# A change to a kernel

A Trainium2 kernel in raw Bass for eight cores. Each change is traced through the code before it is run; then its result is given, and at the end why.

## The inputs

From the reference program:

~~~python
kernel_name = 'mk_sandwich_d1_jaxref_1024_da26eb'
def setup_inputs(seed: int = 0):
    np.random.seed(seed)
    _w = jnp.asarray
    def _L0_attn_setup():
        import jax, jax.numpy as jnp
        import numpy as np
        import math
        EMB = 1024
        HEADS = 16
        W_STD = 0.02
        key = jax.random.key(seed)
        kx, kk, kq, kv, ku = jax.random.split(key, 5)
        b, t, e = (2, 2048, EMB)
        x = jax.random.normal(kx, (b, t, e), dtype=jnp.float32)
        Wk = jax.random.normal(kk, (e, e), dtype=jnp.float32) * W_STD
        Wq = jax.random.normal(kq, (e, e), dtype=jnp.float32) * W_STD
        lim = 1.0 / math.sqrt(e)
        Wv = jax.random.uniform(kv, (e, e), dtype=jnp.float32, minval=-lim, maxval=lim)
        Wu = jax.random.uniform(ku, (e, e), dtype=jnp.float32, minval=-lim, maxval=lim)
        bu = jnp.zeros((e,), dtype=jnp.float32)
        return {'x': x, 'Wk': Wk, 'Wq': Wq, 'Wv': Wv, 'Wu': Wu, 'bu': bu}
    _L0_attn_in = _L0_attn_setup()
    def _L0_ffn_setup():
        import jax, jax.numpy as jnp
        import numpy as np
        R = 64
        key = jax.random.key(seed)
        k1, k2, k3 = jax.random.split(key, 3)
        B, S, D_IN, D_OUT = (8, 4096, 1024, 1024)
        x = jax.random.normal(k1, (B, S, D_IN), dtype=jnp.float32)
        weight = jax.random.normal(k2, (D_OUT, D_IN), dtype=jnp.float32) * (1.0 / np.sqrt(D_IN))
        disha = jax.random.normal(k3, (R, D_OUT), dtype=jnp.float32) * 0.01
        return {'x': x, 'weight': weight, 'disha': disha}
    _L0_ffn_in = _L0_ffn_setup()
    _d = {
        "L0_attn_x": _L0_attn_in["x"],
        "L0_attn_Wk": _L0_attn_in["Wk"],
        "L0_attn_Wq": _L0_attn_in["Wq"],
        "L0_attn_Wv": _L0_attn_in["Wv"],
        "L0_attn_Wu": _L0_attn_in["Wu"],
        "L0_attn_bu": _L0_attn_in["bu"],
        "L0_ffn_weight": _L0_ffn_in["weight"],
        "L0_ffn_disha": _L0_ffn_in["disha"],
    }
    _x0 = _d["L0_attn_x"]
    _d["L0_attn_x"] = jax.random.normal(jax.random.fold_in(jax.random.key(seed), 1), (16, 2048, 1024), dtype=_x0.dtype)
    del _x0
    return _d
~~~

## The kernel

This version passes the check below. Parts that the changes do not touch are left out, as marked.

~~~python
import contextlib
import numpy as np
import ml_dtypes
import concourse.bass as bass
import concourse.mybir as mybir
from concourse.bass_utils import run_bass_kernel_spmd
F32 = mybir.dt.float32
BF16 = mybir.dt.bfloat16
AF = mybir.ActivationFunctionType
ALU = mybir.AluOpType
NB = 2
T = 2048
D = 1024
NTC = 16
NDC = 8
NFC = 8
NW = 4
NUN = NB * NW * NFC
NST = 16
NG = NUN * NST
NGL = NG - NFC * NST
NIT = NB * NTC
QR = 10
EPS = 1e-5
SCALE = 0.125
class Chain:
    def __init__(self, eng, sem):
        self.eng, self.sem, self.n = eng, sem, 0
    def tick(self, inst):
        inst.then_inc(self.sem, 1)
        self.n += 1
    def wait(self):
        self.eng.wait_ge(self.sem, self.n)
class Timetable:
    def __init__(self):
        self.order = []
        self.at = {}
        self.fill = [[] for _ in range(NG)]
        self.head = [[] for _ in range(4)]
        self.tail = []
        self.done = {}
        self.ends = [-9, -9]
        self.due = []
        for n in range(NG // 8 - 1):
            if n % 2 or 8 * n >= NGL:
                self.due.append((8 * n + 10, [("A", n)]))
        for tc in range(NTC):
            self.due.append((self.ln_step(tc) + 12, [("L", tc, 0), ("L", tc, 1)]))
        self.due.sort()
        for c in range(4):
            self.head[c] = [("K", 0, 0, c)]
            if c < 2:
                self.head[c] += [("Q", 0, c, 0)]
            self.head[c] += [("V", 0, 0, 2 * c), ("V", 0, 0, 2 * c + 1)]
            for g in self.head[c]:
                self.enter(g)
        for b in range(NB):
            for w in range(NW):
                self.window(b, w)
        n0 = NIT - 2
# ... lines 61 to 65 left out
    def enter(self, g):
        self.at[g] = len(self.order)
        self.order.append(g)
    @staticmethod
    def step(s):
        if s < NGL:
            u, st = divmod(s, NST)
            return u, st // 8, st % 8
        sub, k = divmod(s - NGL, NST * NFC // 2)
        return NUN - NFC + k // 8, sub, k % 8
    @staticmethod
    def parts(g):
        if g[0] == "gap":
            return g[1]
        if g[0] == "K":
            return NDC - g[2]
        if g[0] == "Q":
            return g[3] + 1
        if g[0] == "A":
            return 2 if 8 * g[1] >= NGL else 4
        if g[0] in ("X", "L"):
            return 4
        return 16 if g[0] == "V" else 8
    @staticmethod
    def weight(g):
        return {"V": 0.5, "X": 0.28, "L": 0.28, "A": 0.28}.get(g[0], 1.0)
    def lay(self, groups, s0, s1):
        def attempt(rate):
            t, ends, due, out = float(s0), list(self.ends), list(self.due), []
            todo = list(groups)
            while todo or (due and due[0][0] < s1):
                if due and due[0][0] <= t:
                    now = due.pop(0)[1]
                elif todo:
                    now = [todo.pop(0)]
                else:
                    t = max(t, due[0][0])
                    continue
                for g in now:
                    if g[0] == "gap":
                        t += g[1]
                        continue
                    t = max(t, ends[-2] + 2)
                    n = self.parts(g)
                    took = max(n * self.weight(g) / rate, 1.0)
                    run = {}
                    for i in range(n):
                        run.setdefault(int(t + i * took / n), []).append(i)
                    out.append((g, run))
                    t += took
                    ends = [ends[-1], max(run)]
            return t, ends, due, out
        lo, hi = 0.5, 40.0
        for _ in range(30):
            mid = (lo + hi) / 2
            if attempt(mid)[0] > s1:
                lo = mid
            else:
                hi = mid
        _, self.ends, self.due, out = attempt(hi)
        for g, run in out:
            self.enter(g)
            for s, i in run.items():
                self.fill[s].append((g, i[0], i[-1] + 1))
            self.done[g] = max(run)
    @staticmethod
    def ln_step(tc):
        return NFC * NST * (1 + tc // 7) + 4 + 18 * (tc % 7)
    def window(self, b, w):
        wi = b * NW + w
        s0 = wi * NFC * NST
        y = [[("Y", (wi - 1) * 4 + t, h) for h in range(2)] for t in range(4)]
        x = [[("X", (wi - 1) * 4 + t, h) for h in range(2)] for t in range(4)]
        f = [[("F", (wi - 1) * 4 + t, h) for h in range(2)] for t in range(4)]
        if w == 0:
            late = [y[0], y[1] + x[0], f[0], y[2] + x[1], f[1], y[3] + x[2], f[2] + x[3],
                    [("gap", 2)] + f[3]]
            for fc in range(NFC):
                g = [("Q", b, 1, 0)] if b and fc == 0 else []
                if fc < 7:
                    g += [("K", b, fc + 1, q) for q in range(4)]
                    g += [("Q", b, 0, fc + 1), ("Q", b, 1, fc + 1)]
                p = fc // 2 + 1
                if p < 4:
                    g += [("V", b, p, 4 * (fc % 2) + i) for i in range(4)]
                if wi:
                    g += late[fc]
                lead = 5 if wi == 0 and fc == 0 else 0
                self.lay(g, s0 + fc * NST + lead, s0 + (fc + 1) * NST - 1)
        elif w < 3:
            q = [("Q", b, w + 1, fc) for fc in range(NFC)]
            self.due += [(s0 + 16 * fc - 15, [q[fc]]) for fc in range(2, NFC)]
            self.due.sort()
            self.lay([q[0], q[1]], s0, s0 + 14)
            gap = ("gap", 2)
            self.lay([*y[0], *y[1], gap, *x[0], gap, *f[0], *y[2], *x[1], gap, *f[1], *y[3], *x[2],
                      gap, *f[2], *x[3], gap, *f[3]], s0 + 15, s0 + 127)
        elif b + 1 < NB:
            gap = ("gap", 2)
            self.lay([], s0, s0 + 14)
            self.lay([*y[0], *y[1], *x[0], gap, *f[0], *y[2], *x[1], gap, *f[1], *y[3], *x[2], gap,
                      *f[2]], s0 + 15, s0 + 94)
            self.lay([*x[3]] + [("K", b + 1, 0, i) for i in range(4)] + [*f[3], ("Q", b + 1, 0, 0)]
                     + [("V", b + 1, 0, i) for i in range(8)], s0 + 94, s0 + 126)
        else:
            gap = ("gap", 2)
            n = NIT - 4
            self.lay([], s0, s0 + 14)
            yl, xl, fl = [[[(k, n + i, h) for h in range(2)] for i in range(2)] for k in "YXF"]
            self.lay([*y[0], *y[1], gap, *x[0], gap, *f[0], *y[2], *x[1], gap, *f[1], *y[3]],
                     s0 + 15, s0 + 73)
            self.lay([*x[2], gap, *f[2], *yl[0], *x[3], gap, *f[3], *yl[1], *xl[0], gap,
                      *fl[0], ("gap", 4), *xl[1], gap, *fl[1]], s0 + 74, s0 + 126)
    def services(self):
        self.dve = [[] for _ in range(NG + len(self.tail) + 1)]
        self.sp = [[] for _ in range(NG + len(self.tail) + 1)]
        self.pool = [[] for _ in range(NG + len(self.tail) + 1)]
        self.wq_order = [(b, w, fc) for b in range(NB) for w in (0, 2, 3) for fc in range(NFC)]
        chain = []
# ... lines 185 to 187 left out
        def put(s, it):
            self.sp[s].append(it)
        def drain(s, upto=None, most=1):
            while chain and (most > 0 or upto in chain):
# ... lines 192 to 200 left out
                elif it[0] == "Lc":
                    if it[1] + 1 < NTC:
                        put(s + 1, ("xl", it[1] + 1))
        def after(g, s):
            if g[0] == "V":
                self.dve[s].append(("ev", g))
                if g[3] == 7 and (g[2] + 2 < 4 or g[1] + 1 < NB):
                    nb, np_ = (g[1], g[2] + 2) if g[2] + 2 < 4 else (g[1] + 1, g[2] - 2)
                    self.pool[s].append(("wv", nb, np_))
            elif g[0] == "K":
                self.dve[s].append(("ev", g))
                if g[3] == 3:
                    nb, nf = (g[1], g[2] + 2) if g[2] + 2 < 8 else (g[1] + 1, g[2] - 6)
                    if nb < NB:
                        self.pool[s].append(("wk", nb, nf))
                        mask.append((s + 6, ("mk", nb, nf)))
            elif g[0] == "Q":
                self.dve[s].append(("ev", g))
                if g[2]:
                    i = self.wq_order.index((g[1], 0 if g[2] == 1 else g[2], g[3])) + 2
                    if i < len(self.wq_order):
                        self.pool[s].append(("wq", i))
                        mask.append((s + 6, ("mq", i)))
            elif g[0] == "Y":
                drain(s, ("Yc", g[1] - 1), 0)
                self.dve[s].append(("ev", g))
                chain.extend([("Ya", g[1])] if g[2] == 0 else
                             [(i, g[1]) for i in ("Yb", "Yc", "Yd", "Ye", "Yf")])
                if g[2] == 1:
                    if (g[1] + 2) // 4 == g[1] // 4 and g[1] + 2 < NIT - 2:
                        put(s + 1 if s < NG else s, ("ao", g[1] + 2))
            elif g[0] == "A":
                self.dve[s].append(("ev", g))
                u, sub, _ = self.step(8 * g[1])
                if not (8 * g[1] >= NGL and sub):
                    put(s + 1 if s < NG else s, ("ob", g[1]))
                if u % NFC == NFC - 1 and not (8 * g[1] >= NGL and sub):
                    n = u // NFC * 4 + (2 * sub if 8 * g[1] >= NGL else 0)
                    put(s + 3 if s < NG else s, ("ao", n))
                    put(s + 3 if s < NG else s, ("ao", n + 1))
            elif g[0] == "X":
                self.dve[s].append(("ev", g))
            elif g[0] == "L":
                self.dve[s].append(("ev", g))
                if g[2] == 1:
                    put(s + 1, ("ls", g[1]))
            else:
                drain(s, ("Fd", g[1] - 1), 0)
                self.dve[s].append(("ev", g))
                chain.extend([("Fa", g[1])] if g[2] == 0 else
                             [("Fb", g[1]), ("Fc", g[1]), ("Fd", g[1])])
        mask = [(0, ("mk", 0, 1)), (0, ("mq", 1)), (7, ("mk", 0, 2)), (7, ("mq", 2))]
        room = 0.0
        self.pool[0] = [("wk", 0, 2), ("wq", 2), ("wv", 0, 2)]
        for s in range(NG):
            u, st = divmod(s, NST)
            wi, fc = divmod(u, NFC)
            k = s - wi * NFC * NST
            if s >= NGL and st % 8 == 7:
                self.dve[s].append(("norm", s // 8))
            elif s < NGL and st == NST - 1:
                self.dve[s] += [("norm", 2 * u), ("norm", 2 * u + 1)]
            if 8 <= s < 72 and s % 4 == 0:
# ... lines 264 to 299 left out
def build_nc():
    tt = Timetable()
    nc = bass.Bass("TRN2", target_bir_lowering=False)
    x_d = nc.dram_tensor("x", [NB, T, D], F32, kind="ExternalInput").ap()
    w_d = {k: nc.dram_tensor(k, [D, D], F32, kind="ExternalInput").ap()
           for k in ("wk", "wq", "wu", "wf")}
    w_d["wv"] = nc.dram_tensor("wv", [512, 2048], F32, kind="ExternalInput").ap()
    bu_d = nc.dram_tensor("bu", [1, D], F32, kind="ExternalInput").ap()
    disha_d = nc.dram_tensor("disha", [64, D], F32, kind="ExternalInput").ap()
    mku_d = nc.dram_tensor("mku", [128, 128], BF16, kind="ExternalInput").ap()
    mkl_d = nc.dram_tensor("mkl", [128, 128], BF16, kind="ExternalInput").ap()
    ln_d = nc.dram_tensor("ln_b", [T, D], BF16).ap()
    o_d = nc.dram_tensor("o_b", [2, D, 512], BF16).ap()
    out_d = nc.dram_tensor("out", [NB, T, D], F32, kind="ExternalOutput").ap()
    es = contextlib.ExitStack()
    def sb(name, shape, dt):
        return es.enter_context(nc.sbuf_tensor(name, shape, dt))
    def pst(name, n):
        return es.enter_context(nc.psum_tensor(name, [128, n], F32))
    def sem(name):
        return es.enter_context(nc.semaphore(name))
    kfm = sb("kfm", [128, NFC * T], BF16)
    vp = sb("vp", [128, NTC * 16 * 65], BF16)
    lnxt = sb("lnxt", [128, NDC * T], BF16)
    qf = sb("qf", [128, QR * 512], BF16)
    wut = sb("wut", [128, NDC * D], BF16)
    wft = sb("wft", [128, NDC * D], BF16)
    wkb = [sb(f"wkb{j}", [128, D], BF16) for j in range(2)]
    wqb = [sb(f"wqb{j}", [128, D], BF16) for j in range(2)]
    wvb = [sb(f"wvb{j}", [128, NDC * 256], BF16) for j in range(2)]
    pt = [sb(f"pt{j}", [128, 1024], BF16) for j in range(4)]
    ob = [sb(f"ob{j}", [128, 512], BF16) for j in range(2)]
    aot = [sb(f"aot{j}", [128, D], BF16) for j in range(2)]
    xt = [sb(f"xt{j}", [128, D], F32) for j in range(3)]
    yt = sb("yt", [128, D], F32)
    xt.append(yt)
    obt = [sb(f"obt{j}", [128, 512], BF16) for j in range(2)]
    lnt = sb("lnt", [128, D], BF16)
    ft = sb("ft", [128, D], F32)
    lnb = [sb(f"lnb{j}", [128, D], BF16) for j in range(3)]
    lnx2 = sb("lnx2", [128, D], BF16)
# ... lines 341 to 346 left out
    def fam(pfx):
        t = sb(pfx, [128, 2 * 18], F32)
        return [dict(st=t[:, 18 * j:18 * j + 12], mv=t[:, 18 * j + 12:18 * j + 14],
                     mean=t[:, 18 * j + 12:18 * j + 13], var=t[:, 18 * j + 13:18 * j + 14],
                     rstd=t[:, 18 * j + 14:18 * j + 15], nb=t[:, 18 * j + 15:18 * j + 16],
                     ve=t[:, 18 * j + 16:18 * j + 17], nm=t[:, 18 * j + 17:18 * j + 18])
                for j in range(2)]
# ... lines 354 to 356 left out
    psF = [pst("psF0", 512), pst("psF1", 512)]
    lnp = [lnb[0], lnb[1], lnb[2], lnx2]
    d2 = aot[0]
    ld_mask, ld_bu, ld_disha = sem("ld_mask"), sem("ld_bu"), sem("ld_disha")
    ld_wk = [sem(f"ld_wk{j}") for j in range(2)]
    ld_wq = [sem(f"ld_wq{j}") for j in range(2)]
    ld_wv = [sem(f"ld_wv{j}") for j in range(2)]
    ld_wu, ld_wf = sem("ld_wu"), sem("ld_wf")
    m_wk, m_wq, d2_rdy, weff = sem("m_wk"), sem("m_wq"), sem("d2_rdy"), sem("weff")
    ld_x = [sem(f"ld_x{j}") for j in range(4)]
    ln1_st, ln1a, ln1b = sem("ln1_st"), sem("ln1a"), sem("ln1b")
    idn_v, tr_mm, tr_ev = sem("idn_v"), sem("tr_mm"), sem("tr_ev")
    st_ln = sem("st_ln")
    ln_ld1 = sem("ln_ld1")
    ones_v = sem("ones_v")
    s_mm, p_exp, av_mm, nrm = sem("s_mm"), sem("p_exp"), sem("av_mm"), sem("nrm")
    f_mm, f_ev = sem("f_mm"), sem("f_ev")
    st_ob = [sem(f"st_ob{j}") for j in range(2)]
# ... lines 375 to 382 left out
    def sync_program(e):
        def lnx_dst(tc):
            return lnxt[:].rearrange("p (dc t) -> p dc t", dc=NDC)[:, :, tc * 128:(tc + 1) * 128]
# ... lines 386 to 397 left out
        for s in range(NG + len(tt.tail) + 1):
            for it in tt.sp[s]:
                if it[0] == "ao":
# ... lines 401 to 404 left out
                    if n >= 2:
                        e.wait_ge(f_mm, tt.at[("Y", n - 2, 1)] + 1)
                    done = 64 * (wi + 1) if wi < NB * NW - 1 else 64 * (wi + 1 + t // 2)
                    e.wait_ge(st_ob[0], done)
# ... lines 409 to 412 left out
                elif it[0] == "ob":
# ... lines 414 to 417 left out
                    q0, nq = (2 * sub, 2) if 8 * n >= NGL else (0, 4)
                    e.wait_ge(f_ev, tt.at[("A", n)] + 1)
                    if fc == 0 and wi >= 2:
                        e.wait_ge(f_mm, tt.at[("Y", (wi - 2) * 4 + 3, 1)] + 1)
                    e.dma_start(o_d[wi % 2, fc * 128:(fc + 1) * 128, q0 * 128:(q0 + nq) * 128],
                                obt[k % 2][:, 0:nq * 128]).then_inc(st_ob[k % 2], 16)
# ... lines 424 to 428 left out
                elif it[0] == "ls":
                    tc = it[1]
                    e.wait_ge(f_ev, tt.at[("L", tc, 1)] + 1)
                    e.dma_start(ln_d[tc * 128:(tc + 1) * 128, :], lnt[:]).then_inc(st_ln, 16)
                elif it[0] == "xo":
                    n = it[1]
                    if n < 2:
                        e.wait_ge(ln1a, NTC)
                    else:
                        e.wait_ge(st_out[n % 2], 16 * (n // 2))
                    e.dma_start(xt[n % 2][:], x_d[n // NTC, (n % NTC) * 128:(n % NTC + 1) * 128, :]
                                ).then_inc(ld_x[n % 2], 16)
                elif it[0] == "xl":
                    tc = it[1]
                    if tc == 0:
                        e.wait_ge(ln1a, NTC)
                    else:
                        e.wait_ge(ln1b, tc)
                    e.dma_start(xt[2][:], x_d[1, tc * 128:(tc + 1) * 128, :]).then_inc(ld_x[2], 16)
                else:
                    tc = it[1]
                    e.wait_ge(st_ln, 16 * (tc + 1))
                    if tc == 0:
                        e.wait_ge(f_mm, tt.at[("Q", 0, 3, 7)] + 1)
                    e.dma_start(lnx_dst(tc), ln_d[tc * 128:(tc + 1) * 128, :]
                                .rearrange("p (dc t) -> p dc t", dc=NDC)).then_inc(ln_ld1, 16)
        for j in range(2):
            e.wait_ge(st_out[j], 16 * NIT // 2)
    def pe_program(e):
        def s_step(s):
# ... lines 459 to 461 left out
            if u == 0:
                e.wait_ge(f_ev, max(tt.at[("Q", 0, 0, 0)], tt.at[("K", 0, 0, s // 4)]) + 1)
            elif s % NST == 0 or (s >= NGL and sub == 0 and j == 0):
                e.wait_ge(f_ev, max(tt.at[("Q", b, w, fc)], tt.at[("K", b, fc, 3)]) + 1)
            if s >= 2:
                e.wait_ge(p_exp, s - 1)
# ... lines 468 to 476 left out
            for i in range(2):
# ... lines 478 to 481 left out
                m = e.matmul(ps[:, 512 + i * 256:512 + (i + 1) * 256], kfm[64:128, k0:k0 + 128],
                             qf[64:128, q0:q0 + 256], start=(i == 0), stop=True,
                             tile_position=(64, 0), skip_group_check=True)
            m.then_inc(s_mm, 1)
        def av_unit(s):
            u, kc = divmod(s, NST)
            b, w, fc = u // 32, (u // 8) % 4, u % 8
            p = pt[s % 4]
            if s == 0:
                e.wait_ge(ones_v, 1)
            if u == 0:
                e.wait_ge(f_ev, tt.at[("V", 0, 0, kc // 2)] + 1)
            elif kc == 0 and w == 0 and fc % 2 == 0:
                e.wait_ge(f_ev, tt.at[("V", b, fc // 2, 7)] + 1)
            e.wait_ge(p_exp, s + 1)
            for h in range(2):
                if kc == 0 and u:
                    e.wait_ge(nrm, 2 * u - 1 + h)
                v0 = (kc * 16 + fc * 2 + h) * 65
                for qb in range(4):
                    m = e.matmul(psO[h][:, qb * 66:qb * 66 + 65],
                                 p[:, h * 512 + qb * 128:h * 512 + (qb + 1) * 128],
                                 vp[:, v0:v0 + 65], start=(kc == 0 and qb == 0),
                                 stop=(kc == NTC - 1), skip_group_check=True)
            m.then_inc(av_mm, 1)
        def av_step(s):
            if s < NGL:
# ... lines 509 to 517 left out
            for i in range(2):
                kc = 2 * j + i
                for h in range(2):
                    for qb in range(2):
                        v0 = (kc * 16 + fc * 2 + h) * 65
                        c0 = (h * 2 + qb) * 66
                        m = e.matmul(ps[:, c0:c0 + 65],
# ... lines 525 to 528 left out
                                     skip_group_check=True)
            m.then_inc(av_mm, 1)
        def ln_wait(b, c):
            if b == 0:
                e.wait_ge(tr_ev, 8 * (c + 1))
            else:
                e.wait_ge(ln_ld1, 64 * (c + 1))
        def group(g, lo, hi):
            gi = tt.at[g]
            ps = psF[gi % 2]
            if lo == 0 and gi >= 2:
                e.wait_ge(f_ev, gi - 1)
            if g[0] == "K":
                _, b, fc, q = g
                if lo == 0:
                    e.wait_ge(m_wk, b * NFC + fc + 1)
                    if fc == 0:
                        ln_wait(b, q)
                for i in range(lo, hi):
                    dc = fc + i
# ... lines 549 to 551 left out
            elif g[0] == "Q":
                _, b, w, fc = g
                qi = tt.wq_order.index((b, 0 if w == 1 else w, fc))
                if lo == 0:
                    e.wait_ge(m_wq, qi + 1)
                    if fc == 0 and w < 2:
                        ln_wait(b, w)
                for i in range(lo, hi):
                    m = e.matmul(ps[:, :], wqb[qi % 2][:, i * 128:(i + 1) * 128],
                                 lnxt[:, i * T + w * 512:i * T + (w + 1) * 512],
                                 start=(i == 0), stop=(i == fc))
            elif g[0] == "V":
                _, b, p, tp = g
                if lo == 0:
                    e.wait_ge(ld_wv[p % 2], 16 * (b * 2 + p // 2 + 1))
                    if p == 0:
                        ln_wait(b, tp // 2)
                for i in range(lo, hi):
                    k, dc = divmod(i, NDC)
                    t0 = dc * T + (2 * tp + k) * 128
                    m = e.matmul(ps[:, k * 256:(k + 1) * 256], lnxt[:, t0:t0 + 128],
                                 wvb[p % 2][:, dc * 256:(dc + 1) * 256],
                                 start=(i == 0), stop=(dc == NDC - 1), skip_group_check=True)
            elif g[0] == "A":
                n = g[1]
                u, sub, _ = tt.step(8 * n)
                q0 = 2 * sub if 8 * n >= NGL else 0
                e.wait_ge(nrm, n + 1)
                for i in range(lo, hi):
                    m = e.matmul(ps[:, i * 128:(i + 1) * 128],
                                 ob[u % 2][:, (q0 + i) * 128:(q0 + i + 1) * 128], idn[:],
                                 start=(i == 0), stop=True, skip_group_check=True)
            elif g[0] in ("X", "L"):
# ... lines 585 to 588 left out
                for i in range(lo, hi):
                    dc = 4 * half + i
                    m = e.matmul(ps[:, i * 128:(i + 1) * 128], src[:, dc * 128:(dc + 1) * 128],
                                 idn[:], start=(i == 0), stop=True, skip_group_check=True)
            elif g[0] == "Y":
                _, n, half = g
                src, q0 = aot[n % 2], 0
                if n >= NIT - 2:
                    src, q0 = wvb[0], (n % 2) * D
                    if lo == 0:
                        e.wait_ge(f_ev, tt.at[("A", NG // 8 - 1)] + 1)
                elif lo == 0:
                    e.wait_ge(ld_ao[n % 2], 16 * (n // 2 + 1))
                    e.wait_ge(ld_wu, 128)
                for i in range(lo, hi):
                    m = e.matmul(ps[:, :], src[:, q0 + i * 128:q0 + (i + 1) * 128],
                                 wut[:, i * D + half * 512:i * D + (half + 1) * 512],
                                 start=(i == 0), stop=(i == NDC - 1))
            else:
                _, n, half = g
                if lo == 0:
                    e.wait_ge(f_ev, tt.at[("X", n, 1)] + 1)
                    e.wait_ge(weff, 8)
                for i in range(lo, hi):
# ... lines 613 to 615 left out
            if hi == tt.parts(g):
                m.then_inc(f_mm, 1)
        def turn(tc):
            for h in range(2):
# ... lines 620 to 634 left out
        for i, g in enumerate(first):
# ... lines 636 to 638 left out
            if i in (4, 8):
                s_step(i // 2 - 2)
                s_step(i // 2 - 1)
        e.wait_ge(tr_ev, 2 * NTC)
        def paired(s):
            return s // (NFC * NST) % NW == 0
        def fill(s):
            for g, lo, hi in tt.fill[s]:
                group(g, lo, hi)
# ... lines 648 to 692 left out
    def act_program(e):
        def normalise(tc):
            e.wait_ge(ln1_st, tc + 1)
            if tc >= 4:
                e.wait_ge(tr_mm, 2 * (tc - 3))
            f = fam1[tc % 2]
            e.activation(lnp[tc % 4][:], xt[tc % 4][:], AF.Identity, bias=f["nb"],
                         scale=f["rstd"]).then_inc(ln1a, 1)
        def turned(tc):
            for h in range(2):
                e.wait_ge(tr_mm, 2 * tc + h + 1)
                dst = lnxt[:].rearrange("p (dc t) -> p dc t", dc=NDC)
                e.activation(dst[:, 4 * h:4 * h + 4, tc * 128:(tc + 1) * 128],
                             psO[h][:, :].rearrange("p (dc t) -> p dc t", dc=4), AF.Copy
                             ).then_inc(tr_ev, 1)
        def exp(s):
            e.wait_ge(s_mm, s + 1)
            if s >= 4:
                e.wait_ge(av_mm, s - 3)
            e.activation(pt[s % 4][:, :], psS[s % 2][:, :], AF.Exp, scale=SCALE
                         ).then_inc(p_exp, 1)
# ... lines 714 to 728 left out
    def dve_program(e):
        own = Chain(e, dve_own)
        def stats(f, src):
            e.bn_stats(f["st"][:, 0:6], src[:, 0:512])
            own.tick(e.bn_stats(f["st"][:, 6:12], src[:, 512:1024]))
        def moments(f):
            own.wait()
            own.tick(e.bn_aggr(f["mv"], f["st"]))
            own.wait()
            e.tensor_scalar(f["ve"], f["var"], EPS, None, ALU.add).then_inc(v_rdy, 1)
        def evict(g):
            gi = tt.at[g]
            ps = psF[gi % 2]
            e.wait_ge(f_mm, gi + 1)
            if g[0] == "K":
                _, b, fc, q = g
                if b:
                    e.wait_ge(s_mm, ((b * NW - 1) * NFC + fc + 1) * NST)
                op = e.tensor_copy(kfm[:, fc * T + q * 512:fc * T + (q + 1) * 512], ps[:, :])
            elif g[0] == "Q":
                _, b, w, fc = g
                u = (b * NW + w) * NFC + fc
                if u >= QR:
                    e.wait_ge(s_mm, (u - QR + 1) * NST)
                op = e.tensor_copy(qf[:, (u % QR) * 512:(u % QR + 1) * 512], ps[:, :])
            elif g[0] == "V":
                _, b, p, tp = g
                if b:
                    e.wait_ge(av_mm, ((b * NW - 1) * NFC + 2 * p + 2) * NST)
                op = e.tensor_copy(
                    vp[:].rearrange("p (tc g c) -> p tc g c", tc=NTC, g=16)
                    [:, 2 * tp:2 * tp + 2, 4 * p:4 * p + 4, 0:64],
                    ps[:, :].rearrange("p (tc g c) -> p tc g c", tc=2, g=4))
            elif g[0] == "A":
                k = a_order.index(g[1])
                w = 128 * tt.parts(g)
                u, sub, _ = tt.step(8 * g[1])
                if 8 * g[1] >= NGL and sub:
                    fc = u % NFC
                    op = e.tensor_copy(wvb[0][:].rearrange("p (t c) -> p t c", t=2)
                                       [:, :, fc * 128:(fc + 1) * 128],
                                       ps[:, 0:w].rearrange("p (t c) -> p t c", t=2))
                else:
                    if k >= 2:
                        e.wait_ge(st_ob[k % 2], 16 * (k // 2))
                    op = e.tensor_copy(obt[k % 2][:, 0:w], ps[:, 0:w])
            elif g[0] == "X":
                _, n, h = g
                if n and h == 0:
                    e.wait_ge(f_mm, tt.at[("F", n - 1, 1)] + 1)
                elif n == 0 and h == 0:
                    e.wait_ge(tr_mm, 2 * NTC)
                op = e.tensor_copy(lnx2[:, h * 512:(h + 1) * 512], ps[:, :])
            elif g[0] == "L":
# ... lines 783 to 786 left out
            elif g[0] == "Y":
# ... lines 788 to 790 left out
                elif h == 0:
                    e.wait_ge(ln1a, NTC)
                op = e.tensor_tensor(yt[:, h * 512:(h + 1) * 512], ps[:, :],
                                     bub[:, h * 512:(h + 1) * 512], ALU.add)
            else:
# ... lines 796 to 798 left out
                op = e.tensor_copy(ft[:, h * 512:(h + 1) * 512], ps[:, :])
            op.then_inc(f_ev, 1)
        def norm(n):
            u, sub, _ = tt.step(8 * n)
            ps, j = psO[n % 2], n % 2
            if 8 * n < NGL:
                o3 = ps[:, 0:264].rearrange("p (qb c) -> p qb c", qb=4)
                e.wait_ge(av_mm, (u + 1) * NST)
                own.tick(e.reciprocal(rct[j][:], o3[:, :, 64]))
                own.wait()
                if u >= 2 and j == 0:
                    e.wait_ge(f_mm, tt.at[("A", 2 * (u - 2) + 1)] + 1)
                e.tensor_tensor(ob[u % 2][:].rearrange("p (qb h s) -> p qb h s", qb=4, h=2)
                                [:, :, j, :], o3[:, :, 0:64],
# ... lines 813 to 815 left out
            o4 = ps[:, 0:264].rearrange("p (h qb c) -> p h qb c", h=2, qb=2)
            e.wait_ge(av_mm, (n + 1) * 8)
            own.tick(e.reciprocal(rct[j][:].rearrange("p (h qb) -> p h qb", h=2),
                                  o4[:, :, :, 64]))
            own.wait()
            if n - 2 >= NGL // 8:
                e.wait_ge(f_mm, tt.at[("A", n - 2)] + 1)
            else:
                e.wait_ge(f_mm, tt.at[("A", 2 * (u - 2) + 1)] + 1)
            e.tensor_tensor(ob[u % 2][:, sub * 256:(sub + 1) * 256].rearrange(
                                "p (qb h s) -> p h qb s", qb=2, h=2),
# ... lines 827 to 829 left out
        def mask_wk(b, fc):
            n = b * NFC + fc
            e.wait_ge(ld_wk[n % 2], 16 * (n // 2 + 1))
            e.tensor_mul(wkb[n % 2][:, 0:128], wkb[n % 2][:, 0:128], mkl[:]).then_inc(m_wk, 1)
        def mask_wq(i):
            fc = tt.wq_order[i][2]
            e.wait_ge(ld_wq[i % 2], 16 * (i // 2 + 1))
            c = wqb[i % 2][:, fc * 128:(fc + 1) * 128]
            e.tensor_mul(c, c, mku[:]).then_inc(m_wq, 1)
        def ln1_head(tc):
            f = fam1[tc % 2]
            e.wait_ge(ld_x[tc % 4], 16 * (tc // 4 + 1))
            if tc >= 2:
                e.wait_ge(ln1a, tc - 1)
            stats(f, xt[tc % 4])
            moments(f)
            e.tensor_scalar(f["nm"], f["mean"], -1.0, None, ALU.mult).then_inc(v_rdy, 1)
# ... lines 847 to 865 left out
        for s in range(NG + len(tt.tail) + 1):
            for it in tt.dve[s]:
# ... lines 868 to 882 left out
                elif it[0] == "La":
                    tc = it[1]
                    e.wait_ge(ld_x[2], 64 + 16 * (tc + 1))
                    if tc == 0:
                        e.wait_ge(ln1a, NTC)
                    e.bn_stats(fam1[tc % 2]["st"][:, 0:6], xt[2][:, 0:512])
                elif it[0] == "Lb":
# ... lines 890 to 892 left out
                elif it[0] == "Lc":
# ... lines 894 to 896 left out
                    if tc < 2:
                        e.wait_ge(tr_mm, 2 * NTC)
                    else:
                        e.wait_ge(f_mm, tt.at[("L", tc - 2, 1)] + 1)
                    e.tensor_scalar(lnb[tc % 2][:], xt[2][:], f["mean"], f["rstd"],
                                    ALU.subtract, ALU.mult).then_inc(ln1b, 1)
                elif it[0] == "Ya":
                    n = it[1]
                    e.wait_ge(f_ev, tt.at[("Y", n, 0)] + 1)
                    e.bn_stats(famy[n % 2]["st"][:, 0:6], yt[:, 0:512])
                elif it[0] == "Yb":
                    n = it[1]
                    f = famy[n % 2]
                    e.wait_ge(f_ev, tt.at[("Y", n, 1)] + 1)
                    own.tick(e.bn_stats(f["st"][:, 6:12], yt[:, 512:1024]))
                    moments(f)
# ... lines 913 to 916 left out
                    e.tensor_scalar(f["nb"], f["mean"], f["rstd"], -1.0, ALU.mult, ALU.mult)
# ... lines 918 to 929 left out
                elif it[0] == "Yf":
# ... lines 931 to 935 left out
                    elif n:
                        e.wait_ge(f_mm, tt.at[("X", n - 1, 1)] + 1)
                    else:
                        e.wait_ge(tr_mm, 2 * NTC)
                    e.tensor_scalar(lnb[2][:], xt[n % 2][:], f["mean"], f["rstd"],
                                    ALU.subtract, ALU.mult).then_inc(ln2_b, 1)
# ... lines 942 to 951 left out
                    own.tick(e.tensor_scalar(f["nb"], f["mean"], f["rstd"],
                                             famy[n % 2]["nb"], ALU.mult, ALU.subtract))
                    own.wait()
                    own.tick(e.tensor_scalar(x[:], x[:], f["nb"], None, ALU.subtract))
# ... lines 956 to 958 left out
                elif it[0] == "Fa":
                    n = it[1]
                    e.wait_ge(f_ev, tt.at[("F", n, 0)] + 1)
                    e.bn_stats(famf[n % 2]["st"][:, 0:6], ft[:, 0:512])
                elif it[0] == "Fb":
                    n = it[1]
                    f = famf[n % 2]
                    e.wait_ge(f_ev, tt.at[("F", n, 1)] + 1)
                    own.tick(e.bn_stats(f["st"][:, 6:12], ft[:, 512:1024]))
                    moments(f)
# ... lines 969 to 972 left out
                    own.tick(e.tensor_scalar(f["nb"], f["mean"], f["rstd"],
                                             famy[n % 2]["nb"], ALU.mult, ALU.subtract))
                    own.wait()
                    own.tick(e.tensor_scalar(x[:], x[:], f["nb"], None, ALU.subtract))
# ... lines 977 to 982 left out
    def pool_program(e):
        def load_wk(b, fc):
            n = b * NFC + fc
            if n >= 2:
                pb, pf = divmod(n - 2, NFC)
                e.wait_ge(f_mm, tt.at[("K", pb, pf, 3)] + 1)
            e.dma_start(wkb[n % 2][:, 0:(NDC - fc) * 128],
                        w_d["wk"][fc * 128:(fc + 1) * 128, fc * 128:D]).then_inc(ld_wk[n % 2], 16)
        def load_wq(i):
            fc = tt.wq_order[i][2]
            if i >= 2:
                pb, pw, pf = tt.wq_order[i - 2]
                e.wait_ge(f_mm, tt.at[("Q", pb, 1 if pw == 0 else pw, pf)] + 1)
            e.dma_start(wqb[i % 2][:, 0:(fc + 1) * 128],
                        w_d["wq"][fc * 128:(fc + 1) * 128, 0:(fc + 1) * 128]
                        ).then_inc(ld_wq[i % 2], 16)
        def load_wv(b, p):
            n = b * 4 + p
            if n >= 2:
                e.wait_ge(f_mm, tt.at[("V", (n - 2) // 4, (n - 2) % 4, 7)] + 1)
            e.dma_start(wvb[n % 2][:], w_d["wv"][p * 128:(p + 1) * 128, :]
                        ).then_inc(ld_wv[n % 2], 16)
        own = Chain(e, pool_own)
        own.tick(e.memset(mhalf[:], -0.5))
        own.wait()
        for tc in range(NTC):
            f = fam1[tc % 2]
            e.wait_ge(v_rdy, 2 * tc + 2)
            if tc >= 2:
                e.wait_ge(ln1a, tc - 1)
            own.tick(e.tensor_tensor(f["rstd"], f["ve"], mhalf[:], ALU.pow))
            own.wait()
            e.tensor_tensor(f["nb"], f["nm"], f["rstd"], ALU.mult).then_inc(ln1_st, 1)
            if tc in (1, 9):
                load_wk(0, tc // 8)
                load_wq(tc // 8)
            if tc in (3, 11):
                load_wv(0, tc // 8)
        for s in range(NG + len(tt.tail) + 1):
            for it in tt.pool[s]:
                if it[0] == "wk":
                    load_wk(it[1], it[2])
                elif it[0] == "wq":
                    load_wq(it[1])
                elif it[0] == "wv":
                    load_wv(it[1], it[2])
                elif it[0] in ("wu", "wf"):
                    k, i = it
# ... lines 1031 to 1034 left out
                else:
                    k = tt.rs_at[(it[1], it[2])]
                    f = {"Lb": fam1, "Yb": famy, "Ye": famx, "Fb": famf, "Ta": famf}[it[1]][it[2] % 2]
                    e.wait_ge(v_rdy, 2 * NTC + k + 1)
                    e.tensor_tensor(f["rstd"], f["ve"], mhalf[:], ALU.pow).then_inc(r_rdy, 1)
    with es, nc.Block() as block:
# ... lines 1041 to 1046 left out
_NC_CACHE = None
def kernel(L0_attn_x, L0_attn_Wk, L0_attn_Wq, L0_attn_Wv, L0_attn_Wu,
           L0_attn_bu, L0_ffn_weight, L0_ffn_disha):
    global _NC_CACHE
    x = np.ascontiguousarray(np.asarray(L0_attn_x, dtype=np.float32))
    wk = np.asarray(L0_attn_Wk, dtype=np.float32).reshape(8, 128, 8, 128)
    wk = np.ascontiguousarray(wk.transpose(0, 3, 2, 1)).reshape(D, D)
    wq = np.asarray(L0_attn_Wq, dtype=np.float32).reshape(8, 128, 8, 128)
    wq = np.ascontiguousarray(wq.transpose(0, 3, 2, 1)).reshape(D, D)
    wv = np.asarray(L0_attn_Wv, dtype=np.float32).reshape(4, 256, 8, 128)
    wv = np.ascontiguousarray(wv.transpose(0, 3, 2, 1)).reshape(512, 2048)
    wu = np.ascontiguousarray(np.asarray(L0_attn_Wu, dtype=np.float32).T)
    bu = np.ascontiguousarray(np.asarray(L0_attn_bu, dtype=np.float32)).reshape(1, D)
    wf = np.ascontiguousarray(np.asarray(L0_ffn_weight, dtype=np.float32).T)
    dh = np.ascontiguousarray(np.asarray(L0_ffn_disha, dtype=np.float32))
    mku = np.triu(np.ones((128, 128), dtype=np.float32)).astype(ml_dtypes.bfloat16)
    mkl = np.tril(np.ones((128, 128), dtype=np.float32)).astype(ml_dtypes.bfloat16)
    if _NC_CACHE is None:
        _NC_CACHE = build_nc()
# ... lines 1066 to 1076 left out
~~~

## The check

Each version is built for the chip and then run in the instruction-level simulator with its race detector on. The run must end, and the outputs must be finite and agree with the reference within bounds. A version can fail by a data race, a semaphore race, a deadlock, NaN or inf, wrong values, a read of memory that it has not written, or a refusal by the build. The simulator fills memory that was never written with NaN and refuses most reads of bytes that still belong to an earlier tile.

## Change 1, to the kernel above

~~~diff
--- before.py
+++ after.py
@@ -21,6 +21,7 @@
 NGL = NG - NFC * NST
 NIT = NB * NTC
 QR = 10
+NVH = 10
 EPS = 1e-5
 SCALE = 0.125
 class Chain:
@@ -40,7 +41,7 @@
         self.tail = []
         self.done = {}
         self.ends = [-9, -9]
-        self.due = []
+        self.due, self.rest = [], []
         for n in range(NG // 8 - 1):
             if n % 2 or 8 * n >= NGL:
                 self.due.append((8 * n + 10, [("A", n)]))
@@ -51,7 +52,7 @@
             self.head[c] = [("K", 0, 0, c)]
             if c < 2:
                 self.head[c] += [("Q", 0, c, 0)]
-            self.head[c] += [("V", 0, 0, 2 * c), ("V", 0, 0, 2 * c + 1)]
+            self.head[c] += [("V", 0, 0, 4 * c + i) for i in range(4) if 4 * c + i < NVH]
             for g in self.head[c]:
                 self.enter(g)
         for b in range(NB):
@@ -85,10 +86,10 @@
             return 2 if 8 * g[1] >= NGL else 4
         if g[0] in ("X", "L"):
             return 4
-        return 16 if g[0] == "V" else 8
+        return 8
     @staticmethod
     def weight(g):
-        return {"V": 0.5, "X": 0.28, "L": 0.28, "A": 0.28}.get(g[0], 1.0)
+        return {"X": 0.28, "L": 0.28, "A": 0.28}.get(g[0], 1.0)
     def lay(self, groups, s0, s1):
         def attempt(rate):
             t, ends, due, out = float(s0), list(self.ends), list(self.due), []
@@ -137,40 +138,45 @@
         y = [[("Y", (wi - 1) * 4 + t, h) for h in range(2)] for t in range(4)]
         x = [[("X", (wi - 1) * 4 + t, h) for h in range(2)] for t in range(4)]
         f = [[("F", (wi - 1) * 4 + t, h) for h in range(2)] for t in range(4)]
+        rest, self.rest = self.rest, []
+        if wi and w and wi < NB * NW - 1:
+            self.rest = f.pop()
         if w == 0:
             late = [y[0], y[1] + x[0], f[0], y[2] + x[1], f[1], y[3] + x[2], f[2] + x[3],
                     [("gap", 2)] + f[3]]
             for fc in range(NFC):
-                g = [("Q", b, 1, 0)] if b and fc == 0 else []
+                g = [("Q", b, 1, 0), *rest] if b and fc == 0 else []
+                if wi == 0 and fc == 0:
+                    g += [("V", 0, 0, tc) for tc in range(NVH, NTC)]
                 if fc < 7:
                     g += [("K", b, fc + 1, q) for q in range(4)]
                     g += [("Q", b, 0, fc + 1), ("Q", b, 1, fc + 1)]
-                p = fc // 2 + 1
-                if p < 4:
-                    g += [("V", b, p, 4 * (fc % 2) + i) for i in range(4)]
+                if 1 <= fc < 4:
+                    g += [("V", b, 1, tc) for tc in range(NTC) if tc * 3 // NTC == fc - 1]
                 if wi:
                     g += late[fc]
-                lead = 5 if wi == 0 and fc == 0 else 0
+                lead = 2 if wi == 0 and fc == 0 else 0
                 self.lay(g, s0 + fc * NST + lead, s0 + (fc + 1) * NST - 1)
         elif w < 3:
             q = [("Q", b, w + 1, fc) for fc in range(NFC)]
             self.due += [(s0 + 16 * fc - 15, [q[fc]]) for fc in range(2, NFC)]
             self.due.sort()
-            self.lay([q[0], q[1]], s0, s0 + 14)
+            self.lay([q[0], q[1], *rest], s0, s0 + 14)
             gap = ("gap", 2)
             self.lay([*y[0], *y[1], gap, *x[0], gap, *f[0], *y[2], *x[1], gap, *f[1], *y[3], *x[2],
-                      gap, *f[2], *x[3], gap, *f[3]], s0 + 15, s0 + 127)
+                      gap, *f[2], *x[3]], s0 + 15, s0 + 127)
         elif b + 1 < NB:
             gap = ("gap", 2)
-            self.lay([], s0, s0 + 14)
-            self.lay([*y[0], *y[1], *x[0], gap, *f[0], *y[2], *x[1], gap, *f[1], *y[3], *x[2], gap,
-                      *f[2]], s0 + 15, s0 + 94)
-            self.lay([*x[3]] + [("K", b + 1, 0, i) for i in range(4)] + [*f[3], ("Q", b + 1, 0, 0)]
-                     + [("V", b + 1, 0, i) for i in range(8)], s0 + 94, s0 + 126)
+            self.lay(rest, s0, s0 + 14)
+            self.lay([*y[0], *y[1], gap, *x[0], gap, *f[0], *y[2], *x[1]], s0 + 15, s0 + 62)
+            v = [("V", b + 1, 0, tc) for tc in range(NTC)]
+            k = [("K", b + 1, 0, q) for q in range(4)]
+            self.lay([*v[0:3], *f[1], *v[3:5], *y[3], *v[5:7], *x[2], *k[0:2], *f[2], *x[3], *v[7:12],
+                      *k[2:4], *v[12:16], ("Q", b + 1, 0, 0)], s0 + 65, s0 + 126)
         else:
             gap = ("gap", 2)
             n = NIT - 4
-            self.lay([], s0, s0 + 14)
+            self.lay(rest, s0, s0 + 14)
             yl, xl, fl = [[[(k, n + i, h) for h in range(2)] for i in range(2)] for k in "YXF"]
             self.lay([*y[0], *y[1], gap, *x[0], gap, *f[0], *y[2], *x[1], gap, *f[1], *y[3]],
                      s0 + 15, s0 + 73)
@@ -204,9 +210,8 @@
         def after(g, s):
             if g[0] == "V":
                 self.dve[s].append(("ev", g))
-                if g[3] == 7 and (g[2] + 2 < 4 or g[1] + 1 < NB):
-                    nb, np_ = (g[1], g[2] + 2) if g[2] + 2 < 4 else (g[1] + 1, g[2] - 2)
-                    self.pool[s].append(("wv", nb, np_))
+                if g[3] == NTC - 1 and (g[2] == 0 or g[1] + 1 < NB):
+                    self.pool[s].append(("wv", g[1] + g[2], 1 - g[2]))
             elif g[0] == "K":
                 self.dve[s].append(("ev", g))
                 if g[3] == 3:
@@ -251,7 +256,7 @@
                              [("Fb", g[1]), ("Fc", g[1]), ("Fd", g[1])])
         mask = [(0, ("mk", 0, 1)), (0, ("mq", 1)), (7, ("mk", 0, 2)), (7, ("mq", 2))]
         room = 0.0
-        self.pool[0] = [("wk", 0, 2), ("wq", 2), ("wv", 0, 2)]
+        self.pool[0] = [("wk", 0, 2), ("wq", 2)]
         for s in range(NG):
             u, st = divmod(s, NST)
             wi, fc = divmod(u, NFC)
@@ -303,7 +308,7 @@
     x_d = nc.dram_tensor("x", [NB, T, D], F32, kind="ExternalInput").ap()
     w_d = {k: nc.dram_tensor(k, [D, D], F32, kind="ExternalInput").ap()
            for k in ("wk", "wq", "wu", "wf")}
-    w_d["wv"] = nc.dram_tensor("wv", [512, 2048], F32, kind="ExternalInput").ap()
+    w_d["wv"] = nc.dram_tensor("wv", [256, 4096], F32, kind="ExternalInput").ap()
     bu_d = nc.dram_tensor("bu", [1, D], F32, kind="ExternalInput").ap()
     disha_d = nc.dram_tensor("disha", [64, D], F32, kind="ExternalInput").ap()
     mku_d = nc.dram_tensor("mku", [128, 128], BF16, kind="ExternalInput").ap()
@@ -326,7 +331,7 @@
     wft = sb("wft", [128, NDC * D], BF16)
     wkb = [sb(f"wkb{j}", [128, D], BF16) for j in range(2)]
     wqb = [sb(f"wqb{j}", [128, D], BF16) for j in range(2)]
-    wvb = [sb(f"wvb{j}", [128, NDC * 256], BF16) for j in range(2)]
+    wvb = sb("wvb", [128, NDC * 512], BF16)
     pt = [sb(f"pt{j}", [128, 1024], BF16) for j in range(4)]
     ob = [sb(f"ob{j}", [128, 512], BF16) for j in range(2)]
     aot = [sb(f"aot{j}", [128, D], BF16) for j in range(2)]
@@ -360,7 +365,7 @@
     ld_mask, ld_bu, ld_disha = sem("ld_mask"), sem("ld_bu"), sem("ld_disha")
     ld_wk = [sem(f"ld_wk{j}") for j in range(2)]
     ld_wq = [sem(f"ld_wq{j}") for j in range(2)]
-    ld_wv = [sem(f"ld_wv{j}") for j in range(2)]
+    ld_wv = sem("ld_wv")
     ld_wu, ld_wf = sem("ld_wu"), sem("ld_wf")
     m_wk, m_wq, d2_rdy, weff = sem("m_wk"), sem("m_wq"), sem("d2_rdy"), sem("weff")
     ld_x = [sem(f"ld_x{j}") for j in range(4)]
@@ -490,9 +495,9 @@
             if s == 0:
                 e.wait_ge(ones_v, 1)
             if u == 0:
-                e.wait_ge(f_ev, tt.at[("V", 0, 0, kc // 2)] + 1)
-            elif kc == 0 and w == 0 and fc % 2 == 0:
-                e.wait_ge(f_ev, tt.at[("V", b, fc // 2, 7)] + 1)
+                e.wait_ge(f_ev, tt.at[("V", 0, 0, kc)] + 1)
+            elif kc == 0 and w == 0 and fc % 4 == 0:
+                e.wait_ge(f_ev, tt.at[("V", b, fc // 4, NTC - 1)] + 1)
             e.wait_ge(p_exp, s + 1)
             for h in range(2):
                 if kc == 0 and u:
@@ -561,17 +566,14 @@
                                  lnxt[:, i * T + w * 512:i * T + (w + 1) * 512],
                                  start=(i == 0), stop=(i == fc))
             elif g[0] == "V":
-                _, b, p, tp = g
+                _, b, p, tc = g
                 if lo == 0:
-                    e.wait_ge(ld_wv[p % 2], 16 * (b * 2 + p // 2 + 1))
+                    e.wait_ge(ld_wv, 32 * (b * 2 + p + 1))
                     if p == 0:
-                        ln_wait(b, tp // 2)
+                        ln_wait(b, tc // 4)
                 for i in range(lo, hi):
-                    k, dc = divmod(i, NDC)
-                    t0 = dc * T + (2 * tp + k) * 128
-                    m = e.matmul(ps[:, k * 256:(k + 1) * 256], lnxt[:, t0:t0 + 128],
-                                 wvb[p % 2][:, dc * 256:(dc + 1) * 256],
-                                 start=(i == 0), stop=(dc == NDC - 1), skip_group_check=True)
+                    m = e.matmul(ps[:, :], lnxt[:, i * T + tc * 128:i * T + (tc + 1) * 128],
+                                 wvb[:, i * 512:(i + 1) * 512], start=(i == 0), stop=(i == NDC - 1))
             elif g[0] == "A":
                 n = g[1]
                 u, sub, _ = tt.step(8 * n)
@@ -594,7 +596,7 @@
                 _, n, half = g
                 src, q0 = aot[n % 2], 0
                 if n >= NIT - 2:
-                    src, q0 = wvb[0], (n % 2) * D
+                    src, q0 = wvb, (n % 2) * D
                     if lo == 0:
                         e.wait_ge(f_ev, tt.at[("A", NG // 8 - 1)] + 1)
                 elif lo == 0:
@@ -752,20 +754,20 @@
                     e.wait_ge(s_mm, (u - QR + 1) * NST)
                 op = e.tensor_copy(qf[:, (u % QR) * 512:(u % QR + 1) * 512], ps[:, :])
             elif g[0] == "V":
-                _, b, p, tp = g
+                _, b, p, tc = g
                 if b:
-                    e.wait_ge(av_mm, ((b * NW - 1) * NFC + 2 * p + 2) * NST)
+                    e.wait_ge(av_mm, ((b * NW - 1) * NFC + 4 * p + 4) * NST)
                 op = e.tensor_copy(
                     vp[:].rearrange("p (tc g c) -> p tc g c", tc=NTC, g=16)
-                    [:, 2 * tp:2 * tp + 2, 4 * p:4 * p + 4, 0:64],
-                    ps[:, :].rearrange("p (tc g c) -> p tc g c", tc=2, g=4))
+                    [:, tc, 8 * p:8 * p + 8, 0:64],
+                    ps[:, :].rearrange("p (g c) -> p g c", g=8))
             elif g[0] == "A":
                 k = a_order.index(g[1])
                 w = 128 * tt.parts(g)
                 u, sub, _ = tt.step(8 * g[1])
                 if 8 * g[1] >= NGL and sub:
                     fc = u % NFC
-                    op = e.tensor_copy(wvb[0][:].rearrange("p (t c) -> p t c", t=2)
+                    op = e.tensor_copy(wvb[:, 0:2 * D].rearrange("p (t c) -> p t c", t=2)
                                        [:, :, fc * 128:(fc + 1) * 128],
                                        ps[:, 0:w].rearrange("p (t c) -> p t c", t=2))
                 else:
@@ -997,11 +999,13 @@
                         w_d["wq"][fc * 128:(fc + 1) * 128, 0:(fc + 1) * 128]
                         ).then_inc(ld_wq[i % 2], 16)
         def load_wv(b, p):
-            n = b * 4 + p
-            if n >= 2:
-                e.wait_ge(f_mm, tt.at[("V", (n - 2) // 4, (n - 2) % 4, 7)] + 1)
-            e.dma_start(wvb[n % 2][:], w_d["wv"][p * 128:(p + 1) * 128, :]
-                        ).then_inc(ld_wv[n % 2], 16)
+            n = b * 2 + p
+            if n:
+                e.wait_ge(f_mm, tt.at[("V", (n - 1) // 2, (n - 1) % 2, NTC - 1)] + 1)
+            for k in range(2):
+                e.dma_start(wvb[:, k * 2048:(k + 1) * 2048],
+                            w_d["wv"][p * 128:(p + 1) * 128, k * 2048:(k + 1) * 2048]
+                            ).then_inc(ld_wv, 16)
         own = Chain(e, pool_own)
         own.tick(e.memset(mhalf[:], -0.5))
         own.wait()
@@ -1016,8 +1020,8 @@
             if tc in (1, 9):
                 load_wk(0, tc // 8)
                 load_wq(tc // 8)
-            if tc in (3, 11):
-                load_wv(0, tc // 8)
+            if tc == 3:
+                load_wv(0, 0)
         for s in range(NG + len(tt.tail) + 1):
             for it in tt.pool[s]:
                 if it[0] == "wk":
@@ -1053,8 +1057,8 @@
     wk = np.ascontiguousarray(wk.transpose(0, 3, 2, 1)).reshape(D, D)
     wq = np.asarray(L0_attn_Wq, dtype=np.float32).reshape(8, 128, 8, 128)
     wq = np.ascontiguousarray(wq.transpose(0, 3, 2, 1)).reshape(D, D)
-    wv = np.asarray(L0_attn_Wv, dtype=np.float32).reshape(4, 256, 8, 128)
-    wv = np.ascontiguousarray(wv.transpose(0, 3, 2, 1)).reshape(512, 2048)
+    wv = np.asarray(L0_attn_Wv, dtype=np.float32).reshape(2, 512, 8, 128)
+    wv = np.ascontiguousarray(wv.transpose(0, 3, 2, 1)).reshape(256, 4096)
     wu = np.ascontiguousarray(np.asarray(L0_attn_Wu, dtype=np.float32).T)
     bu = np.ascontiguousarray(np.asarray(L0_attn_bu, dtype=np.float32)).reshape(1, D)
     wf = np.ascontiguousarray(np.asarray(L0_ffn_weight, dtype=np.float32).T)
~~~

### Trace

1. The hunks, in order.
- `NVH = 10` is new; `self.rest` carries deferred groups.
- `head[c]` holds up to four V groups, tc below 10.
- `parts`/`weight`: V becomes 8 parts, weight 1.
- `window`: the last F pair moves to the next window; V is laid as 2 passes of 16; window 3 is relaid, with the next batch's V, K and Q from s0+65.
- `after`: the `wv` loads become (0,1), (1,0), (1,1); `pool[0]` loses one.
- `wv` in DRAM is [256, 4096]; `wvb` is one [128, 4096] tile; `ld_wv` is one semaphore.
- `av_unit` waits, V matmuls, tail reads, V eviction, tail A eviction, `load_wv`, the tc==3 load and the host layout follow.

2. Space and shape. Old `wvb` was two tiles of 8*256*2 = 4096 B per partition, 8192 B together. New is 8*512*2 = 8192 B, so there is no growth. Host: `reshape(2, 512, 8, 128)` then `transpose(0, 3, 2, 1)` gives (2,128,8,512), which flattens to [256, 4096]. Row p*128+r, column dc*512+c is V output p*512+c at input dc*128+r. The matmul takes `wvb[:, i * 512:(i + 1) * 512]` against `lnxt` block i, so the contraction matches. Output is 512 fp32, one 2 KiB bank of `psF`. `start` at i=0 and `stop` at i=7 make one ordinary group.

3. Eviction shape. Destination `[:, tc, 8 * p:8 * p + 8, 0:64]` is 128x8x64; source `"p (g c) -> p g c", g=8` is 128x8x64. Pass p covers head slots 8p..8p+7. `av_unit` reads slot fc*2+h, so pass 0 serves fc 0..3 and pass 1 fc 4..7; `fc // 4` agrees. Column 64 is not touched.

4. Can one `ld_wv` be met early? Load n adds 32 in two DMAs, and the PE waits for 32*(n+1). The Trainium skill's DMA page warns that two in-flight DMAs on a semaphore can fill a count for one another. Here the threshold is the full total of both, and load n+1 first waits `f_mm` for V(n, 15), which follows the PE's wait for n. First: 32; middle (n=2, b=1 p=0): 96; last: 128. No other increments can stand in. These casting DMAs stay on gpsimd, which is the queue for casts.

5. Does each load occur once and in order? (0,0) is issued at tc==3. V(0,0,15) adds `("wv", 0, 1)`; V(0,1,15) adds `("wv", 1, 0)`; V(1,0,15) adds `("wv", 1, 1)`; V(1,1,15) adds none. Four loads, matching n = 0..3. The overwrite is held by the `f_mm` of the previous pass's last group, and PE matmuls complete in order.

6. Tail reuse of `wvb[:, 0:2 * D]`. Its A eviction waits for its own `f_mm`, long after V(1,1,15), whose matmuls waited for load 3. Reads use offset (n%2)*1024, and the writer's t index has stride 1024. They agree.

7. Is V there for AV in unit 0? The head holds tc 0..9: c0 0..3, c1 4..7, c2 8..9. The fill holds 10..15 from step 2. `ln_wait(0, tc // 4)` asks tr_ev 8*(c+1), and `turned` adds two per tc, so four tc give 8. The wait is `V(0,0,kc)`; six groups at one to one and a half steps each finish by about step 11, while kc=15 is used near step 15, and V10 starts at 2. This is ahead at each kc.

8. Does the later placement of K and Q block `s_step(16)`? It waits for K(0,1,3) and Q(0,0,1). Step 0's list is six V, four K, two Q: twelve groups from step 2, bound 15. At one step each they occupy 2..13, so `t` = 14 fits, and the rule `ends[-2] + 2` allows this pace. Q(0,0,1) is eleventh and, since its follower takes at least one step, ends by step 13. A look-ahead of two needs it before step 14. The main PE loop is left out. `s_step` waits `p_exp` for s-1, two score banks, which fits a look-ahead of two; the head's four early calls would equal the first pair hoisted. A longer look-ahead could hang if it asked for Q(0,0,1) before its step, but no printed line shows one.

9. The same for `s_step(512)`: Q(1,0,0) is now last, bound s0+126 = 510, so with one step it ends at 509, before 510. Same margin of three as in step 8.

10. V(1,0,*) starts at 384+65 = 449. Eviction waits av_mm (24+4)*16 = 448, i.e. units 24..27, exactly the readers of slots 0..7 of batch 0. PE stalls only from the group two later, not before step 451. `exp(s)` needs av_mm s-3, so AV cannot lag far; av 447 precedes. Pass 1 waits 512, laid from step 528 on. The write-after-read on `vp` is held.

11. Are batch 1's `lnxt` blocks ready at 449? V takes `ln_wait(1, 0)`: 64, then 128 for tc 4. `ln_step(15)` = 384+4+18 = 406, L due at 418, with its store one step after its eviction. The reload waits `st_ln` and Q(0,3,7), due 256+97 = 353. Where the reload is queued is left out. The wait protects the data; only a hang through the SP order would remain, with nothing printed indicating it.

12. Deferred F. Pops at wi = 1, 2, 3, 5, 6; consumers are wi = 2, 3, 4, 6, 7, each placing `rest` before its first Y. At wi=4 nothing is popped, and `late` still uses f[3]; wi=7 also keeps f[3]. Every F occurs once. F(n) stays before Y(n+1) and X(n+1), so `lnx2`'s wait on `F(n-1,1)` and `famy[n % 2]`'s reuse by n+2 hold. The `drain` order of `Yc` and `Fd` is unchanged.

13. Window 3's list: y0..y3, x0..x3, f0..f2, sixteen V by slices 0:3, 3:5, 5:7, 7:12, 12:16, four K, one Q. No group is missing or doubled. For w=0, `tc * 3 // NTC` gives 6, 5, 5 groups at fc 1, 2, 3: V(0,1,15) is done by step 62, before unit 4 at 64.

14. Pool blocking: `wv` sits at V's finishing step and waits for its `f_mm`; the eviction two groups back lies at least two steps earlier in the DVE list, so no cycle forms with the `rstd` requests.

15. Weighing: data layout, counts and buffer reuse all close. The riskiest new access is the write of V(1,0,*) into `vp` from step 449, closed by `e.wait_ge(av_mm, ((b * NW - 1) * NFC + 4 * p + 4) * NST)`. The remaining risk is a hang from tight placement in steps 8, 9 and 11, against lines left out. The forecast is a pass.

Verdict before the run: it passes the check (chance of passing: 74 in 100).

### Result

The version passed the check. It also gave the right result on a Trainium2 chip.

## Why change 1 passed

A near version failed with a data race:

~~~text
RaceCondition: Single-core race (core 0)
READ(wvb) without proper synchronization with prior op WRITE(wvb) that updates ld_wv to 80, but this READ only waited on ld_wv >= 64. The prior op is SDMA packets on SWDGE queue 0 (qPoolDynamic) engines 0,1,2,3,4,5,6,7,8,9,10,11,12,13,14,15 (#20 on engine 0).
Prior Instruction I-23634 :  PL DMACopy out=[dt.bfloat16@wvb_set:[[4096, 128], [1, 2048]]] in=[dt.float32@wv_set:[[4096, 128], [1, 2048]]] queue=qPoolDynamic mode=Copy oob_is_err=True cce_op=AluOpType.bypass single_packet=False ant_dge_precooked=False  update:S[ld_wv]+=16
[cut]
~~~

From that version to this one:

~~~diff
--- before.py
+++ after.py
@@ -153,5 +153,5 @@
                     g += [("Q", b, 0, fc + 1), ("Q", b, 1, fc + 1)]
                 if 1 <= fc < 4:
-                    g += [("V", b, 1, tc) for tc in range(NTC) if tc % 3 == fc - 1]
+                    g += [("V", b, 1, tc) for tc in range(NTC) if tc * 3 // NTC == fc - 1]
                 if wi:
                     g += late[fc]
~~~

The weak spot is the single `wvb`. `load_wv` for n = 2 (batch 1, pass 0) may overwrite it once `f_mm` reaches the count of `("V", 0, 1, NTC - 1)`, and `after` queues the load when that same group is placed. This protects the reads of all 16 groups of the pass only if tc 15 comes last in the PE's order. The rule comes from the code; the message shows what follows when it breaks.

`tc * 3 // NTC == fc - 1` keeps it: fc 1 gets tc 0 to 5, fc 2 gets 6 to 10, fc 3 gets 11 to 15. Under `tc % 3 == fc - 1`, tc 15 falls in fc 1 (0, 3, 6, 9, 12, 15), while fc 2 and fc 3 still read `wvb` for ten more groups.

The message fits. Loads 0 and 1 bring `ld_wv` to 64, and the first half of load 2 makes it 80. The racing read waited only for 64, which is pass 1's `32 * (b * 2 + p + 1)` at b = 0. The part of the message shown does not name the reader. The load waits for tc 15, so the groups up to it are done, and pass 0 of batch 1 waits for 96; that leaves those ten groups.

Pass 0 runs 0 to 15 in the head and first fill, and again through the slices of window 3, so its last group is also tc 15. `av_unit` relies on the same order when it waits only for `NTC - 1`.

The trace in hindsight. The forecast was right. Steps 5 and 13 decided it, but only in part: step 5 takes tc 15 to be "the previous pass's last group" without testing it, and step 13 recounts 6, 5, 5 without saying that this order is what protects `wvb`.

Step 12 is false as worded: "F(n) stays before Y(n+1)". The lists lay `*y[1]` before `*f[0]` and `*y[2]` before `*f[1]`; the claim holds for the deferred pair against the next window's first Y. F(n) does precede X(n+1). Step 10 is loose: slots 0..7 of batch 0 are read by fc 0..3 of every window, and units 24..27 are only the last of these readers; the count of 448 covers all units up to 27, so its conclusion stands.

The look-ahead in step 8 is a guess about left-out lines, and step 11 leaves the reload's place open. The pass settles both hang doubts for this schedule, and step 9's with them.

To carry over. When a buffer's reload or a reader waits for one group standing for a whole pass, list the order in which the schedule issues the pass's groups and check that the named group really is last.
